# A change to a kernel

A Trainium2 kernel in raw Bass. Each change is traced through the code before it is run; then its result is given, and at the end why.

## The inputs

From the reference program:

~~~python
kernel_name = 'mk_seq_postln_d2_jaxref_r8_3eb74a'
~~~

The reference program's inputs, by name, type and shape:

~~~text
L0_attn_x: float32 [2, 512, 256]
L0_attn_w_q: float32 [256, 256]
L0_attn_b_q: float32 [256]
L0_attn_w_k: float32 [256, 256]
L0_attn_b_k: float32 [256]
L0_attn_w_v: float32 [256, 256]
L0_attn_b_v: float32 [256]
L0_attn_w_g: float32 [256, 256]
L0_attn_b_g: float32 [256]
L0_attn_w_o: float32 [256, 256]
L0_attn_b_o: float32 [256]
L0_attn_gn_weight: float32 [256]
L0_attn_gn_bias: float32 [256]
L0_ffn_w1: float32 [704, 256]
L0_ffn_w2: float32 [704, 256]
L0_ffn_w3: float32 [256, 704]
L1_attn_Wq: float32 [16, 256, 16]
L1_attn_bq: float32 [16, 16]
L1_attn_Wk: float32 [16, 256, 16]
L1_attn_bk: float32 [16, 16]
L1_attn_Wv: float32 [16, 256, 16]
L1_attn_bv: float32 [16, 16]
L1_attn_Wo: float32 [256, 256]
L1_attn_bo: float32 [256]
L1_ffn_W_router: float32 [8, 256]
L1_ffn_W_sgate: float32 [1, 256]
L1_ffn_Ws_gate_up: float32 [256, 1408]
L1_ffn_Ws_down: float32 [704, 256]
L1_ffn_We_gate_up: float32 [8, 256, 352]
L1_ffn_We_down: float32 [8, 176, 256]
~~~

## The kernel

This version passes the check below. Parts that the changes do not touch are left out, as marked.

~~~python
import concourse.bass as bass
from concourse import mybir
from contextlib import ExitStack
import numpy as np
P = 128
D = 256
KD = D // P
NT = 8
NB = 2
TB = NT // NB
RH, RD = 8, 32
AH, AD = 16, 16
F0 = 704
FM = 6
NE, FE, FS = 8, 176, 704
# ... lines 16 to 19 left out
EPS = 1e-5
# ... lines 21 to 24 left out
SA = 16.0
SW = 64.0
UN = 1.0 / (SA * SW)
W_QKVG = 0
W_O0 = W_QKVG + KD * 4 * D
# ... lines 30 to 36 left out
W_TOT = W_ROUT + KD * NR
# ... lines 38 to 50 stand in the diff
    rest = [("wo", W_O0, 2 * KD * D, 1024), ("wqkv1", W_QKV1, KD * 3 * D, 768), ("wup", W_UP, KD * 2 * HID, STAGE),
            ("wdown", None, (HK - 1) * D, 1024), ("wtail", W_TAIL, D + KD * NR, STAGE)]
    for name, first, n, step in rest:
# ... lines 54 to 56 left out
    return out
# ... lines 58 to 65 stand in the diff
    "rt": "T0.41 D0.25 d0.75", "rc": "A0.42 D1.30", "mu": "T1.80 A0.31 D1.22", "mt": "T1.01 A1.20 D1.10",
# ... lines 67 to 70 left out
LATE = 11
# ... lines 72 to 86 left out
def dependences():
    need = {}
    def add(step, *after):
        need[step] = [x for x in after if x]
# ... lines 91 to 103 stand in the diff
            at(t > 3 and i < TB - 1, ("kv", t - 4)))
        add(("rot", t), ("proj", t), at(t > 1, ("tqk", t - 2)), at(t > 1 and (t - 2) % TB < TB - 1, ("kv", t - 2)))
        add(("tqk", t), ("rot", t), at(t > 2, ("ret", t - 3)))
        for hf in range(2):
# ... lines 108 to 123 stand in the diff
            if layer < 3:
# ... lines 125 to 128 left out
            add(("up", b, m), *(("tx", 0, t) for t in tiles), ("quant", 2), at(m > 1, ("cut", b, m - 2)),
                at(b and m < 2, ("cut", 0, FM - 2 + m)))
# ... lines 131 to 151 left out
        for part, c in ((0, 2), (1, MC - 1), (2, MC - 1)):
# ... lines 153 to 155 left out
def pv_at(n):
    return ("pv", n // (AH // 4 * TB), n // TB % (AH // 4), n % TB)
def engine_times(step):
    out = [(w[0], float(w[1:])) for w in COST[step[0]].split()]
    part = {"mx": lambda: mx_heads(step[2]) * (step[2] + 1) / 6, "se": lambda: se_heads(step[3]) * (TB - step[3]) / 6.4,
            "pv": lambda: (TB - step[3]) * 0.35}.get(step[0])
    if part:
        out = [(e, w * part()) for e, w in out]
# ... lines 164 to 180 stand in the diff
        for x in need[step]:
# ... lines 182 to 186 left out
    for step in reversed(ordered):
# ... lines 188 to 190 left out
    tiles = {("A", i): [i - 9, 0.0] for i in range(RING_A)}
    tiles.update({("B", i): [i - 9, 0.0] for i in range(RING_B)})
    kept = None
    end, tile_of = {}, {}
    landed = [4.1 + 1.6 * i + (1.5 if i > 2 else 0) for i in range(5)]
    left = {step: len(x) for step, x in need.items()}
    ready = [step for step in need if not left[step]]
    while ready:
        best = []
        for step in ready:
# ... lines 201 to 207 stand in the diff
                ring = "B" if step[0] == "mt" and step[2] == 2 else RING_OF[step[0]]
# ... lines 209 to 211 left out
                    fit = [x for x in tiles if x != kept and ring in (x[0], "B")]
# ... lines 213 to 215 left out
        first = min(x[0] for x in best)
        start, step, tile = max((x for x in best if x[0] <= first + SLACK), key=lambda x: (
            span[x[1]] + URGE.get(name_of(x[1]), 0.0) + NUDGE.get(x[1], 0.0), -x[0]))
# ... lines 219 to 233 left out
        for x in after[step]:
            left[x] -= 1
            if not left[x]:
                ready.append(x)
# ... lines 238 to 251 stand in the diff
NTH = occurrences()
LAYER = {"dn": 1, "md": 3}
def psum_places():
    user, done, out = {}, 0, {}
    for step in SCHEDULE:
        if step[0] not in RING_OF:
            continue
        done += 1
        tile, before = TILE_OF[step], None
        if step[0] != "pv" or step[3] == 0:
            before = user.get(tile)
            user[tile] = step
# ... lines 264 to 270 stand in the diff
    source = {"xT": xT, "wqkvg": wqkvg, "wo": wo, "wqkv1": wqkv1, "wup": wup, "wdown": wdown, "wtail": wtail}
    with ExitStack() as ctx:
        def sb(name, shape, dt=f32):
            return ctx.enter_context(nc.sbuf_tensor(name, shape, dt))
        def sem(name):
            return ctx.enter_context(nc.semaphore(name))
        ws = sb("cut_weights", [P, 2, W_TOT], f16)
        stage = sb("stage", [P, NSTAGE, STAGE])
        X = sb("residual", [P, NT, D])
# ... lines 280 to 288 stand in the diff
        veps = sb("ln_var_eps", [P, 4])
        rstd = sb("ln_rstd", [P, 4])
        half = sb("minus_half", [P, RH])
# ... lines 292 to 297 left out
        class Carve:
            def __init__(self, arena):
                self.arena, self.at = arena, 0
            def __call__(self, dims, dt=f32):
# ... lines 302 to 309 left out
                names = "abcdef"[:len(dims)]
# ... lines 311 to 322 stand in the diff
        QKT = cut([3, 4, P])
        PT = cut([2, 2, 2, 2, P])
        TS = cut([TB - 1, D])
# ... lines 326 to 337 stand in the diff
        KT = cut([AH // 2, TB * P], f16)
# ... lines 339 to 342 left out
        cut = Carve(arena2)
# ... lines 344 to 348 left out
        cut.at = work_at
# ... lines 350 to 352 left out
        cut = Carve(arena2)
# ... lines 354 to 366 left out
        def psum16(step):
# ... lines 368 to 370 left out
            return psA[at][:, 0, :].bitcast(f16) if RING_OF[step[0]] == "B" else psA[at][:, :, :].bitcast(f16)
# ... lines 372 to 378 stand in the diff
        bias_head, bias_cut = sem("bias_heads"), sem("bias_cut")
        block_in = sem("block_in")
# ... lines 381 to 387 stand in the diff
            for what in ("ln_var", "ln_rstd", "ln_done", "z_ready", "x_head", "x_rest"))
# ... lines 389 to 395 stand in the diff
        exped, causal, yu = sem("exp_done"), sem("causal_done"), sem("pv_copied")
        v_init = sem("v_columns_set")
# ... lines 398 to 400 left out
        ident = con[:, C_ID:C_ID + P]
# ... lines 402 to 410 left out
        block = ctx.enter_context(nc.Block())
        @block.sync
        def _(sp):
# ... lines 414 to 420 left out
            sp.dma_start(bias_raw[0:2, :], bias_rows.partition_broadcast(2)).then_inc(bias_in, 16)
# ... lines 422 to 428 stand in the diff
            load(4)
            sp.dma_start(raw12, w12.rearrange("(k p) n -> p k n", p=P)).then_inc(raw_in, 16)
# ... lines 431 to 435 left out
            for t in range(NT):
                sp.wait_ge(ln_done[3], NTH[("ln", 3, t)])
                sp.dma_start(out[t * P:(t + 1) * P, :], X[:, t, :]).then_inc(out_done, 16)
            sp.wait_ge(out_done, 16 * NT)
# ... lines 440 to 446 stand in the diff
                last = PLACE[step][2]
                if last is None:
                    return
                if last[0] == "tq":
                    pe.wait_ge(q_up, NTH[last])
                    pe.wait_ge(k_up, NTH[last])
                elif last[0] == "qk":
                    pe.wait_ge(st_rest, NTH[last])
                    pe.wait_ge(qkv_copied, NTH[last])
                elif last[0] == "pv":
                    pe.wait_ge(yu, NTH[("pv", last[1], last[2], TB - 1)] // TB)
                elif last[0] in ("wo", "dn", "md"):
                    layer = LAYER.get(last[0], last[1])
                    pe.wait_ge(z_ready[layer], NTH[("ln", layer, last[-1])])
# ... lines 461 to 467 stand in the diff
                n = len(lhs)
                ins = None
                for k in range(n):
                    if ready:
                        ready(k)
                    for a, b in ((0, 0), (0, 1), (1, 0)):
                        for dst, col in out_of:
                            ins = mm(dst, lhs[k][a], rhs(k, b, col), start=(k == 0 and a == 0 and b == 0),
                                     stop=(bias_at is None and k == n - 1 and a == 1))
                if bias_at is not None:
                    if ready:
                        ready(n)
                    for dst, col in out_of:
                        at = bias_at + col
                        ins = mm(dst, pick16, bias[:, at:at + dst.shape[-1]], start=False, stop=True)
                return ins
            def x_tiles(t):
                return [[XT[:, a, k, t * P:(t + 1) * P] for a in range(2)] for k in range(KD)]
            for step in SCHEDULE:
# ... lines 487 to 490 left out
                if kind == "proj":
# ... lines 492 to 498 left out
                    def weights(k):
                        if k < KD:
                            pe.wait_ge(rest_cut, NTH[("split", 1 + k)])
# ... lines 502 to 509 stand in the diff
                    claim(step)
# ... lines 511 to 521 left out
                elif kind == "kv":
                    t = step[1]
                    pe.wait_ge(rotated, t + 1)
# ... lines 525 to 531 stand in the diff
                    pe.wait_ge(pT, NTH[("sc", t, 1)])
# ... lines 533 to 535 left out
                    if t == 0:
# ... lines 537 to 549 stand in the diff
                    for k in range(KD):
# ... lines 551 to 564 stand in the diff
                    claim(step)
# ... lines 566 to 596 left out
                elif kind == "qk":
# ... lines 598 to 601 left out
                    if (b, i) == (0, 0):
                        pe.wait_ge(rest_cut, NTH[("split", 6)])
# ... lines 604 to 610 stand in the diff
                    pe.wait_ge(qkv_copied, NTH[("qk", b, i)])
# ... lines 612 to 705 left out
        def _(act):
            for step in SCHEDULE:
                kind, n = step[0], NTH[step]
                ps = psum(step) if kind in RING_OF else None
                if kind == "split":
                    i = step[1]
                    name, _, cols, first = PIECES[i]
# ... lines 713 to 725 stand in the diff
                    act.wait_ge(pe_done, PLACE[step][3])
# ... lines 727 to 736 stand in the diff
                    nc.scalar.activation(PT[:, t % 2, hf], ps[:, :, 0:2 * P].rearrange("p s (g q) -> p s g q", g=2),
                                         ACT.Copy).then_inc(sc_copied, 1)
                elif kind == "wsum":
# ... lines 740 to 749 left out
                    for sign, raw, total in parts:
                        nc.scalar.activation(sign, raw, ACT.Sign)
                        ins = nc.scalar.activation(raw, raw, ACT.Abs, accum_out=total)
# ... lines 753 to 762 stand in the diff
                    ins = nc.scalar.activation(QKT[:, t % 3, :, :].rearrange("p a b -> p (a b)"), ps[:, :], ACT.Copy)
# ... lines 764 to 770 stand in the diff
# ... lines 771 to 839 left out
        def _(dve):
# ... lines 841 to 846 left out
            def link(ins):
                dve.wait_ge(dve_order, mark(ins))
            def finished(step):
                dve.wait_ge(pe_done, PLACE[step][3])
# ... lines 851 to 862 left out
            for step in SCHEDULE:
                kind, n = step[0], NTH[step]
                ps = psum(step) if kind in RING_OF else None
                if kind == "split":
                    i = step[1]
                    (head, src), (rest, _) = split_views(i, 0), split_views(i, 1)
# ... lines 869 to 879 stand in the diff
                    t = step[1]
# ... lines 881 to 886 stand in the diff
                                    qk, cos, ALU.mult).then_inc(rot1, 1)
                elif kind == "rot":
# ... lines 889 to 894 stand in the diff
                elif kind == "kv":
# ... lines 896 to 900 left out
                    if c == 0:
# ... lines 902 to 941 stand in the diff
# ... lines 942 to 987 left out
                elif kind == "qk":
# ... lines 989 to 997 left out
                    for w, scale, at in ((0, UN, 32), (1, 4 * UN, 16)):
                        ins = v.scalar_tensor_tensor(ST[:, i, w, :, at:at + 16],
# ... lines 1000 to 1007 left out
                elif kind == "mx":
# ... lines 1009 to 1011 left out
                    v.tensor_reduce(ST[:, i, 0, h0:h0 + n_h, 48].rearrange("p (h s) -> p s h", s=2),
                                    by_row_tile(ps, n_h)[:, :, :, 0:(i + 1) * P], AX.X, ALU.max,
# ... lines 1014 to 1020 stand in the diff
# ... lines 1021 to 1069 left out
        def _(pool):
            g_ = nc.gpsimd
            count = [0]
            def link(ins):
                count[0] += 1
                ins.then_inc(pool_order, 1)
                pool.wait_ge(pool_order, count[0])
# ... lines 1077 to 1081 left out
            for step in SCHEDULE:
                kind, n = step[0], NTH[step]
                if kind == "proj":
                    t = step[1]
                    if t == 0:
                        pool.wait_ge(con_in, 16)
                    if t < TB:
                        dec = con[:, C_DEC:C_DEC + 2 * RH].unsqueeze(2).to_broadcast([P, 2 * RH, RD // 2])
                        for tab, at in ((tab_cos, C_COS), (tab_sin, C_SIN)):
                            at += t * RD // 2
                            ins = g_.tensor_tensor(tab[:, t], con[:, at:at + RD // 2].unsqueeze(1).to_broadcast([P, 2 * RH, RD // 2]),
                                                   dec, ALU.mult)
# ... lines 1094 to 1102 left out
                elif kind == "sc":
                    _, t, hf = step
                    pool.wait_ge(sc_copied, n)
# ... lines 1106 to 1125 stand in the diff
                    r = 2 * (layer % 2) + m % 2
# ... lines 1127 to 1144 left out
def constants():
    gammas = (1.0 - np.exp(np.linspace(np.log(1 / 32), np.log(1 / 64), RH))).astype(np.float32).astype(np.float64)
    con = np.zeros((P, C_TOT))
    part = np.arange(P)
# ... lines 1149 to 1164 stand in the diff
    con16[0, 2 * P:] = -SA
# ... lines 1166 to 1172 left out
def layout(i):
    turn = np.concatenate([np.concatenate([np.arange(0, RD, 2), np.arange(1, RD, 2)]) + h * RD for h in range(RH)])
    x = i["L0_attn_x"].reshape(NT * P, D)
    a = {"xT": tiled(x.T).reshape(P, KD, NB, TB * P).transpose(0, 2, 1, 3).reshape(P, -1), "x": np.ascontiguousarray(x)}
    a["wqkvg"] = tiled(np.concatenate([i["L0_attn_w_q"][:, turn], i["L0_attn_w_k"][:, turn], i["L0_attn_w_v"],
                                       i["L0_attn_w_g"]], 1))
    a["wo"] = np.concatenate([tiled(i["L0_attn_w_o"]), tiled(i["L1_attn_Wo"])], 1)
    a["wqkv1"] = tiled(np.concatenate([i[f"L1_attn_W{c}"].transpose(1, 0, 2).reshape(D, D) for c in "qkv"], 1))
    gate = np.concatenate([i["L1_ffn_We_gate_up"][e, :, :FE] for e in range(NE)] + [i["L1_ffn_Ws_gate_up"][:, :FS]], 1)
    up = np.concatenate([i["L1_ffn_We_gate_up"][e, :, FE:] for e in range(NE)] + [i["L1_ffn_Ws_gate_up"][:, FS:]], 1)
    a["wup"] = tiled(np.stack([gate.reshape(D, MC, MCW), up.reshape(D, MC, MCW)], 2).reshape(D, -1))
    down = np.concatenate([i["L1_ffn_We_down"].reshape(NE * FE, D), i["L1_ffn_Ws_down"]], 0)
    a["wdown"] = tiled(down[:(HK - 1) * P])
    last = np.concatenate([down[(HK - 1) * P:], np.zeros((P - LAST, D), np.float32)], 0)
# ... lines 1187 to 1196 stand in the diff
    import concourse.bacc as _bacc
# ... lines 1198 to 1200 left out
    for name, a in layout({k: np.asarray(v) for k, v in inputs.items()}).items():
        a = np.ascontiguousarray(a)
        arrays[f"in_{name}"] = a
        args.append(nc.dram_tensor(f"in_{name}", a.shape, mybir.dt.from_np(a.dtype), kind="ExternalInput").ap())
# ... lines 1205 to 1208 left out
~~~

## The check

Each version is built for the chip and then run in the instruction-level simulator with its race detector on. The run must end, and the outputs must be finite and agree with the reference within bounds. A version can fail by a data race, a semaphore race, a deadlock, NaN or inf, wrong values, a read of memory that it has not written, or a refusal by the build. The simulator fills memory that was never written with NaN and refuses most reads of bytes that still belong to an earlier tile. The race detector takes semaphore waits and drains, with what follows from them, as order. Queue order serves between TensorE's matmuls and transposes, except in the row-tile case below; on another engine it does not order a compute instruction's write after an earlier compute instruction's read, whatever the distance. It also counts as data races, when nothing orders them, two engines on one PSUM bank and 32-partition quadrant, reads included; two matmuls from different row tiles of one tiling mode into one bank and quadrant; and two Pool instructions in which different Q7 cores both read or both write the same 16 partitions, the cores being counted from each operand's start partition. A wait on an engine's compute instruction covers its earlier compute instructions. Most reads of SBUF or PSUM bytes last written under another tensor's name are refused, padding included.

## Change 1, to the kernel above

~~~diff
--- before.py
+++ after.py
@@ -38,13 +38,13 @@
 STAGE = 1024
 NSTAGE = 3
 C_ID = 0
-C_G128 = C_ID + P
-C_REST = C_G128 + KD
+C_REST = C_ID + P
 C_COS = C_REST + 1
 C_SIN = C_COS + TB * RD // 2
 C_DEC = C_SIN + TB * RD // 2
-C_IOTA = C_DEC + 2 * RH
-C_TOT = C_IOTA + NE
+C_IOTA = C_DEC + TB * 2 * RH
+C_HEAD = C_IOTA + NE
+C_TOT = C_HEAD + P // RD
 def pieces():
     out = [("xT", 0, KD * TB * P, 0), ("wqkvg", 0, 4 * D, W_QKVG), ("wqkvg", 4 * D, 4 * D, W_QKVG + 4 * D),
            ("xT", KD * TB * P, KD * TB * P, TB * P)]
@@ -58,8 +58,9 @@
 PIECES = pieces()
 COST = {
     "split": "A1.07 D1.49", "bias": "A1.23 D1.39", "wsum": "A2.70", "gsum": "T0.07 D1.07", "quant": "D1.50",
-    "proj": "T3.18 A1.00 d0.73 p1.76", "rot": "D0.94", "tqk": "T1.17 A0.50", "sc": "T0.90 A0.50 p0.60",
-    "kv": "T0.49 D1.77", "ret": "T1.60 A0.30 D0.95 d0.80 p4.40", "gn": "D2.35", "ty": "T0.18 A0.30 D0.40",
+    "cen": "D1.15", "pg": "T2.60 A2.50 d1.20", "proj": "T2.25 A0.90 d0.73 p1.76", "rot": "D1.05", "tqk": "T0.60 A0.50",
+    "sc": "T0.90 A0.50 p0.60", "kv": "T0.49 D0.84", "ret": "T0.90 A1.12", "vr": "T0.40 D0.15 p1.80 a0.38",
+    "rx": "T0.25 D0.42", "yg": "D0.70", "yh": "A0.38 D0.45", "ty": "T0.18 A0.30 D0.40",
     "wo": "T0.74 D0.72 d0.66 p0.70", "ln": "D0.29", "tx": "T0.20 A0.30 D0.46", "up": "T1.70 A0.60 D0.67",
     "cut": "A0.50 P2.26", "dn": "T1.09 D0.44 d0.66 p0.79", "qk": "T3.01 A1.79 D1.08", "tq": "T0.90 A1.00 D1.76",
     "mx": "T0.55 D0.96", "tm": "T0.55 A1.76", "se": "T0.31 A0.80 p0.60", "pv": "T1.10 A0.18", "ya": "T0.54 D0.60",
@@ -91,13 +92,17 @@
     def at(condition, step):
         return step if condition else None
     for i, (name, _, _, first) in enumerate(PIECES):
-        add(("split", i), at(i, ("split", i - 1)), at(i > LATE, pv_at(i - LATE - 1) if i - LATE - 1 < 16 else None))
-    add(("bias", 0), ("split", 1))
+        if i in (1, 2):
+            add(("cen", i), at(i > 1, ("cen", 1)))
+        add(("split", i), at(i, ("split", i - 1)), at(i in (1, 2), ("cen", i)), at(i > LATE, pv_at(i - LATE - 1) if i - LATE - 1 < 16 else None))
+    add(("bias", 0), ("cen", 2))
     add(("bias", 1), ("bias", 0), ("split", 4))
     for i in range(3):
         add(("wsum", i), ("split", 4), at(i, ("wsum", i - 1)))
         add(("quant", i), ("gsum",))
     add(("gsum",), ("wsum", 2))
+    for b in range(NB):
+        add(("pg", b), ("split", 3 if b else 2), at(b, ("pg", 0)))
     for t in range(NT):
         b, i = divmod(t, TB)
         add(("proj", t), ("split", 3 if b else 2), ("bias", 0), at(t > 1, ("rot", t - 2)), at(t > 3, ("ret", t - 4)),
@@ -108,16 +113,17 @@
             add(("sc", t, hf), ("tqk", t), at(hf, ("sc", t, 0)), at(t > 1, ("ret", t - 2)))
         if i < TB - 1:
             add(("kv", t), ("rot", t), at(i, ("kv", t - 1)), at(t >= TB, ("ret", TB - 1)))
-        add(("ret", t), ("sc", t, 0), ("sc", t, 1), at(i, ("kv", t - 1)), at(t > 1, ("gn", t - 2)))
-        add(("gn", t), ("ret", t), at(t > 1, ("ty", 0, t - 2)))
-    for layer, mixed in ((0, "gn"), (2, "ya")):
-        for t in range(NT):
-            b, i = divmod(t, TB)
-            if layer:
-                add(("ya", b, i), ("pv", b, AH // 4 - 1, TB - 1), at(t > 1, ("ty", 2, t - 2)))
-            last = ("wo", layer, t - 1) if t else at(layer, ("wo", 0, NT - 1))
-            add(("ty", layer, t), (mixed, b, i) if layer else (mixed, t), last)
-            add(("wo", layer, t), ("ty", layer, t), ("split", 4), at(t > 1, ("ln", layer, t - 2)))
+        add(("ret", t), ("sc", t, 0), ("sc", t, 1), at(i, ("kv", t - 1)), at(t > 1, ("yg", t - 2)))
+        add(("vr", t), ("ret", t), at(t > 1, ("rx", t - 2)))
+        add(("rx", t), ("vr", t), at(t > 1, ("yg", t - 2)))
+        add(("yg", t), ("rx", t), ("pg", b), at(t > 1, ("yh", t - 2)))
+        add(("yh", t), ("yg", t), at(t > 1, ("wo", 0, t - 2)))
+        add(("wo", 0, t), ("yh", t), ("split", 4), at(t > 1, ("ln", 0, t - 2)))
+    for t in range(NT):
+        b, i = divmod(t, TB)
+        add(("ya", b, i), ("pv", b, AH // 4 - 1, TB - 1), at(t > 1, ("ty", t - 2)))
+        add(("ty", t), ("ya", b, i), at(t > 1, ("wo", 2, t - 2)), ("wo", 0, NT - 1))
+        add(("wo", 2, t), ("ty", t), at(t > 1, ("ln", 2, t - 2)))
     for layer, of in enumerate(("wo", "dn", "wo", "md")):
         for t in range(NT):
             add(("ln", layer, t), (of, layer, t) if of == "wo" else (of, t))
@@ -164,17 +170,17 @@
     return out
 def name_of(step):
     kind = step[0]
-    if kind in ("split", "bias", "wsum", "gsum", "quant"):
+    if kind in ("split", "bias", "wsum", "gsum", "quant", "cen"):
         return kind
-    if kind in ("ty", "wo", "ln", "tx"):
+    if kind in ("wo", "ln", "tx"):
         return kind + str(step[1]) + "ab"[step[2] // TB]
-    return kind + "ab"[step[1] if kind in ("up", "cut", "qk", "tq", "mx", "tm", "se", "pv", "ya") else step[1] // TB]
+    return kind + "ab"[step[1] if kind in ("pg", "up", "cut", "qk", "tq", "mx", "tm", "se", "pv", "ya") else step[1] // TB]
 def schedule():
     need = dependences()
     after = {step: [] for step in need}
     last_of_kind = {}
     for step in need:
-        key = step[:2] if step[0] in ("ln", "tx") else step[0]
+        key = step[:2] if step[0] in ("ln", "tx", "wo") else step[0]
         if key in last_of_kind:
             need[step].append(last_of_kind[key])
         last_of_kind[key] = step
@@ -201,7 +207,7 @@
             times = engine_times(step)
             start = max([end[x] - (2.0 if step[0] == "md" and x[0] == "mt" else 0.0) for x in need[step]]
                         + [free[times[0][0]]])
-            if step[0] == "split" and step[1] < len(landed):
+            if step[0] in ("split", "cen") and step[1] < len(landed):
                 start = max(start, landed[step[1]])
             tile = None
             if step[0] in RING_OF:
@@ -238,14 +244,14 @@
     assert len(order) == len(need)
     return order, tile_of
 RING_A, RING_B = 3, 2
-RING_OF = {"proj": "A", "tqk": "B", "sc": "A", "kv": "B", "ret": "B", "ty": "B", "wo": "B", "tx": "B",
+RING_OF = {"pg": "A", "proj": "A", "tqk": "B", "sc": "A", "kv": "B", "ret": "B", "vr": "B", "rx": "B", "ty": "B", "wo": "B", "tx": "B",
            "gsum": "B", "up": "A", "dn": "B", "qk": "A", "tq": "A", "mx": "A", "tm": "B", "se": "A",
            "pv": "B", "ya": "B", "rt": "B", "mu": "A", "mt": "A", "md": "B"}
 SCHEDULE, TILE_OF = schedule()
 def occurrences():
     seen, out = {}, {}
     for step in SCHEDULE:
-        key = step[:2] if step[0] in ("ln", "tx") else step[0]
+        key = step[:2] if step[0] in ("ln", "tx", "wo") else step[0]
         seen[key] = seen.get(key, 0) + 1
         out[step] = seen[key]
     return out
@@ -264,7 +270,7 @@
         out[step] = (*tile, before, done)
     return out
 PLACE = psum_places()
-def build_two_layers(nc: bass.Bass, xT, x, wqkvg, wo, wqkv1, wup, wdown, wtail, w12, w3, bias_rows, gnorm_rows,
+def build_two_layers(nc: bass.Bass, xT, x, wqkvg, wo, wqkv1, wup, wdown, wtail, w12, w3, bias_rows, gate_cols,
                      consts, consts16, block_decay, out):
     f32, f16, u32 = mybir.dt.float32, mybir.dt.float16, mybir.dt.uint32
     ALU, ACT, AX = mybir.AluOpType, mybir.ActivationFunctionType, mybir.AxisListType
@@ -280,9 +286,9 @@
         XT = sb("x_transposed", [P, 2, KD, NT * P], f16)
         con = sb("constants", [P, C_TOT])
         con16 = sb("constants16", [P, 3 * P], f16)
-        bias = sb("bias_rows", [P, 9 * D], f16)
+        bias = sb("bias_rows", [P, 8 * D], f16)
         Y = sb("y", [P, 2, D])
-        YT = sb("y_transposed", [P, 2, D], f16)
+        YT = sb("y_transposed", [P, 2, 2, D], f16)
         Z = sb("z", [P, 4, D])
         stats = sb("ln_stats", [P, 4, 6])
         mv = sb("ln_mean_var", [P, 4, 2])
@@ -311,12 +317,12 @@
                 return view.rearrange(f"p ({' '.join(names)}) -> p {' '.join(names)}",
                                       **{c: d for c, d in zip(names, dims)})
         cut = Carve(arena1)
-        bias_raw = cut([9 * D])
-        gnorm = cut([2 * D])
+        bias_raw = cut([8 * D])
+        gate_col = cut([4 * KD])
         tab_cos = cut([TB, 2 * RH, RD // 2])
         tab_sin = cut([TB, 2 * RH, RD // 2])
         QK0 = cut([2, 2 * D])
-        VG = cut([4, 2 * D])
+        V0 = cut([4, D])
         ROT = cut([2, 2 * D])
         R1 = cut([2, 2 * D])
         R2 = cut([2, 2 * D])
@@ -326,12 +332,13 @@
         block_g = cut([D])
         ones = cut([P])
         KVM = cut([D])
-        CENT = cut([2, D])
-        SQ = cut([D])
-        GA = cut([2, D])
-        GC = cut([2, D])
-        TH = cut([2, D])
-        gsmall = cut([2, 4, RH])
+        SG = cut([NB, KD, TB * P])
+        TH = cut([KD, TB * P])
+        SQ = cut([2, D])
+        RT = cut([2, D])
+        v_sum = cut([3, RH])
+        head_var = cut([2, RH])
+        head_rstd = cut([2, RH])
         cut = Carve(arena1)
         ST = cut([TB, 2, AH, 64], f16)
         QT = cut([AH // 2, TB * P], f16)
@@ -372,7 +379,7 @@
         pe_done = sem("pe_done")
         piece_in = [sem(f"piece_in{i}") for i in range(len(PIECES))]
         head_cut, rest_cut = sem("head_cut"), sem("rest_cut")
-        con_in, con16_in, bias_in, gnorm_in = (sem(n) for n in ("con_in", "con16_in", "bias_in", "gnorm_in"))
+        con_in, con16_in, bias_in, gate_in = (sem(n) for n in ("con_in", "con16_in", "bias_in", "gate_in"))
         x_in = [sem(f"x_in{b}") for b in range(NB)]
         raw_in = sem("raw_in")
         tables, ready0 = sem("tables_ready"), sem("memsets_done")
@@ -381,7 +388,11 @@
         evac0, rot1, rot2, rotated = sem("qkvg_copied"), sem("rot_first_term"), sem("rot_second_term"), sem("rotated")
         sc_copied = sem("scores_copied")
         qkT, pT, state = sem("qk_transposed"), sem("masked_scores"), sem("state_ready")
-        tanh0, gates, gvar, grstd = sem("gate_tanh"), sem("gates_ready"), sem("gn_var"), sem("gn_rstd")
+        v_centred = sem("v_centred")
+        gate_linear, tanh0, gates = sem("gate_linear"), sem("gate_tanh"), sem("gates_ready")
+        ret_copied, gvar, grstd, rstd_read = sem("retention_copied"), sem("gn_var"), sem("gn_rstd"), sem("gn_rstd_read")
+        rstd_wide = sem("gn_rstd_wide")
+        y0_ready, y0_head, y0_rest = sem("gated_ready"), sem("gated_head"), sem("gated_rest")
         y_ready, y_head, y_rest = sem("y_ready"), sem("y_head"), sem("y_rest")
         ln_var, ln_rstd, ln_done, z_ready, x_head, x_rest = (
             [sem(f"{what}{layer}") for layer in range(4)]
@@ -389,7 +400,6 @@
         sums, quant = sem("weight_sums_ready"), sem("quantized")
         up_tanh, hidden, h_head, h_rest = sem("up_tanh"), sem("hidden"), sem("h_head"), sem("h_rest")
         st_head, st_rest, qkv_copied = sem("stack_heads"), sem("stack_rests"), sem("qkv_copied")
-        centered = sem("centered")
         thresholds, logit_read = sem("thresholds_ready"), sem("logits_read")
         q_up, k_up = sem("q_stack_transposed"), sem("k_stack_transposed")
         maxed, q_max = sem("row_max"), sem("q_max_transposed")
@@ -422,7 +432,7 @@
             load(2)
             sp.dma_start(con[:, :], consts).then_inc(con_in, 16)
             sp.dma_start(con16[:, :], consts16).then_inc(con16_in, 16)
-            sp.dma_start(gnorm, gnorm_rows.partition_broadcast(P)).then_inc(gnorm_in, 16)
+            sp.dma_start(gate_col[:, 0:3 * KD], gate_cols).then_inc(gate_in, 16)
             load(3)
             sp.dma_start(block_g, block_decay).then_inc(block_in, 16)
             sp.dma_start(X[:, 0:TB, :], x[0:TB * P, :].rearrange("(t p) d -> p t d", p=P)).then_inc(x_in[0], 16)
@@ -440,7 +450,8 @@
         @block.tensor
         def _(pe):
             mm = nc.tensor.matmul
-            reader = {"proj": evac0, "tqk": qkT, "sc": sc_copied, "kv": state, "ret": centered, "ty": y_rest,
+            reader = {"pg": gate_linear, "proj": evac0, "tqk": qkT, "sc": sc_copied, "kv": state, "ret": ret_copied,
+                      "vr": gvar, "rx": rstd_read, "ty": y_rest,
                       "gsum": thresholds, "up": hidden, "mx": maxed, "tm": q_max, "se": exped,
                       "ya": y_ready, "rt": logit_read, "mu": mu_h, "mt": mt_rest}
             def claim(step):
@@ -461,7 +472,7 @@
                 elif last[0] == "tx":
                     pe.wait_ge(x_rest[last[1]], NTH[last])
                 elif last[0] == "ya":
-                    pe.wait_ge(y_ready, NTH[("ty", 2, last[1] * TB + last[2])])
+                    pe.wait_ge(y_ready, NTH[("ty", last[1] * TB + last[2])])
                 else:
                     pe.wait_ge(reader[last[0]], NTH[last])
             def cut_product(out_of, lhs, rhs, bias_at=None, ready=None):
@@ -502,8 +513,19 @@
                         else:
                             pe.wait_ge(bias_cut, 1)
                             pe.wait_ge(con16_in, 16)
-                    ins = cut_product([(ps[:, 0, :], 0), (ps[:, 1, :], 512)], x_tiles(t),
-                                      lambda k, b, c: w[:, b, k, c:c + 512], 0, None if t else weights)
+                    ins = cut_product([(ps[:, 0, :], 0), (ps[:, 1, 0:D], 512)], x_tiles(t),
+                                      lambda k, b, c: w[:, b, k, c:c + (D if c else 512)], 0, None if t else weights)
+                elif kind == "pg":
+                    b = step[1]
+                    pe.wait_ge(rest_cut, NTH[("split", 3 if b else 2)])
+                    claim(step)
+                    w = ws[:, :, W_QKVG:W_O0].rearrange("p a (k n) -> p a k n", k=KD)
+                    for g in range(KD):
+                        for k in range(KD):
+                            for a, c in ((0, 0), (0, 1), (1, 0)):
+                                ins = mm(ps[:, g, :], w[:, a, k, 3 * D + g * P:3 * D + (g + 1) * P],
+                                         XT[:, c, k, b * TB * P:(b + 1) * TB * P], start=(k == 0 and a == 0 and c == 0),
+                                         stop=(k == KD - 1 and a == 1))
                 elif kind == "tqk":
                     t = step[1]
                     pe.wait_ge(rotated, t + 1)
@@ -525,7 +547,7 @@
                     claim(step)
                     for g in range(2):
                         ins = mm(ps[:, g * P:(g + 1) * P], ROT[:, t % 2, D + g * P:D + (g + 1) * P],
-                                 VG[:, t % 4, g * P:(g + 1) * P], start=True, stop=True)
+                                 V0[:, t % 4, g * P:(g + 1) * P], start=True, stop=True)
                 elif kind == "ret":
                     t = step[1]
                     c = t % TB
@@ -537,13 +559,27 @@
                         pe.wait_ge(con_in, 16)
                     if c:
                         for g in range(2):
-                            mm(ps[:, g * P:(g + 1) * P], QKT[:, t % 3, g, :], TS[:, c - 1, g * P:(g + 1) * P],
+                            mm(ps[:, g * P:(g + 1) * P], TS[:, c - 1, g * P:(g + 1) * P], QKT[:, t % 3, g, :],
                                start=(g == 0), stop=False, skip_group_check=True)
-                    for h in range(RH):
-                        g, s = divmod(h, 4)
-                        ins = mm(ps[:, h * RD:(h + 1) * RD], PT[:, t % 2, s // 2, s % 2, g, :],
-                                 VG[:, t % 4, h * RD:(h + 1) * RD],
-                                 start=(h == 0 and not c), stop=(h == RH - 1), skip_group_check=True)
+                    for g in range(2):
+                        for s in range(4):
+                            h = 4 * g + s
+                            ins = mm(ps[32 * s:32 * s + 32, g * P:(g + 1) * P], V0[:, t % 4, h * RD:(h + 1) * RD],
+                                     PT[:, t % 2, s // 2, s % 2, g, :], start=(g == 0 and not c), stop=(g == 1),
+                                     skip_group_check=True)
+                elif kind == "vr":
+                    t = step[1]
+                    pe.wait_ge(ret_copied, t + 1)
+                    claim(step)
+                    for g in range(2):
+                        ins = mm(ps[:, 4 * g:4 * g + 4], SQ[:, t % 2, g * P:(g + 1) * P], con[:, C_HEAD:C_HEAD + P // RD],
+                                 start=(g == 0), stop=(g == 1), skip_group_check=True)
+                elif kind == "rx":
+                    t = step[1]
+                    pe.wait_ge(rstd_wide, t + 1)
+                    claim(step)
+                    for g in range(2):
+                        ins = nc.tensor.transpose(ps[:, g * P:(g + 1) * P], SQ[:, t % 2, g * P:(g + 1) * P], ident)
                 elif kind == "ty":
                     pe.wait_ge(y_ready, NTH[step])
                     claim(step)
@@ -551,14 +587,14 @@
                         ins = nc.tensor.transpose(ps[:, k * P:(k + 1) * P], Y[:, NTH[step] % 2, k * P:(k + 1) * P], ident)
                 elif kind == "wo":
                     _, layer, t = step
-                    pe.wait_ge(y_rest, NTH[step])
+                    pe.wait_ge(y_rest if layer else y0_rest, NTH[step])
                     if layer == 0 and t == 0:
                         pe.wait_ge(rest_cut, NTH[("split", 4)])
                     claim(step)
                     first = W_O1 if layer else W_O0
                     w = ws[:, :, first:first + KD * D].rearrange("p a (k n) -> p a k n", k=KD)
-                    ins = cut_product([(ps[:, 0:D], 0)], [[YT[:, a, k * P:(k + 1) * P] for a in range(2)] for k in range(KD)],
-                                      lambda k, b, c: w[:, b, k, :], (8 if layer else 4) * D)
+                    ins = cut_product([(ps[:, 0:D], 0)], [[YT[:, t % 2, a, k * P:(k + 1) * P] for a in range(2)] for k in range(KD)],
+                                      lambda k, b, c: w[:, b, k, :], (7 if layer else 3) * D)
                 elif kind == "tx":
                     _, layer, t = step
                     pe.wait_ge(ln_done[layer], NTH[("ln", layer, t)])
@@ -604,7 +640,7 @@
                         pe.wait_ge(bias_cut, 2)
                     w = ws[:, :, W_QKV1:W_UP].rearrange("p a (k n) -> p a k n", k=KD)
                     ins = cut_product([(ps[:, 0, :], 0), (ps[:, 1, 0:D], 512)], x_tiles(t),
-                                      lambda k, b_, c: w[:, b_, k, c:c + (D if c else 512)], 5 * D)
+                                      lambda k, b_, c: w[:, b_, k, c:c + (D if c else 512)], 4 * D)
                 elif kind == "tq":
                     _, b, i = step
                     pe.wait_ge(st_rest, NTH[("qk", b, i)])
@@ -713,13 +749,15 @@
                     if name == "wdown" and first == 0:
                         act.wait_ge(pe_done, PLACE[("proj", NT - 1)][3])
                     act.wait_ge(piece_in[i], 16)
+                    if i in (1, 2):
+                        act.wait_ge(v_centred, i)
                     dst, src = split_views(i, 0)
                     nc.scalar.activation(dst, src, ACT.Copy, scale=SA if name == "xT" else SW).then_inc(head_cut, 1)
                 elif kind == "bias":
                     if n == 1:
-                        act.wait_ge(bias_in, 16)
+                        act.wait_ge(v_centred, 3)
                         act.wait_ge(ready0, 4)
-                    w = slice(0, 5 * D) if n == 1 else slice(5 * D, 9 * D)
+                    w = slice(0, 4 * D) if n == 1 else slice(4 * D, 8 * D)
                     nc.scalar.activation(bias[0:2, w], bias_raw[0:2, w], ACT.Copy, scale=SW).then_inc(bias_head, 1)
                 elif kind == "proj":
                     t = step[1]
@@ -727,10 +765,22 @@
                     if t >= 2:
                         act.wait_ge(rot1, t - 1)
                         act.wait_ge(rot2, t - 1)
-                    if t >= 4:
-                        act.wait_ge(gates, t - 3)
                     nc.scalar.activation(QK0[:, t % 2], ps[:, 0, :], ACT.Copy, scale=UN)
-                    nc.scalar.activation(VG[:, t % 4], ps[:, 1, :], ACT.Copy, scale=UN).then_inc(evac0, 1)
+                    nc.scalar.activation(V0[:, t % 4], ps[:, 1, 0:D], ACT.Copy, scale=UN).then_inc(evac0, 1)
+                elif kind == "pg":
+                    b = step[1]
+                    act.wait_ge(pe_done, PLACE[step][3])
+                    if b == 0:
+                        act.wait_ge(gate_in, 16)
+                    for g in range(KD):
+                        ins = nc.scalar.activation(SG[:, b, g, :], ps[:, g, :], ACT.Identity, scale=UN,
+                                                   bias=gate_col[:, 2 * KD + g:2 * KD + g + 1])
+                    ins.then_inc(gate_linear, 1)
+                    act.wait_ge(gate_linear, n)
+                    if b:
+                        act.wait_ge(gates, b)
+                    nc.scalar.activation(TH[:, :, :].rearrange("p g t -> p (g t)"), SG[:, b].rearrange("p g t -> p (g t)"),
+                                         ACT.Tanh, scale=0.5).then_inc(tanh0, 1)
                 elif kind == "sc":
                     _, t, hf = step
                     act.wait_ge(pe_done, PLACE[step][3])
@@ -753,10 +803,28 @@
                     ins.then_inc(sums, 1)
                 elif kind == "ret":
                     t = step[1]
-                    act.wait_ge(evac0, t + 1)
+                    act.wait_ge(pe_done, PLACE[step][3])
+                    if t == 0:
+                        act.wait_ge(gate_in, 16)
                     if t >= 2:
-                        act.wait_ge(gates, t - 1)
-                    nc.scalar.activation(TH[:, t % 2, :], VG[:, t % 4, D:2 * D], ACT.Tanh, scale=0.5).then_inc(tanh0, 1)
+                        act.wait_ge(rstd_read, t - 1)
+                    nc.scalar.activation(SQ[:, t % 2, :], ps[:, 0:D], ACT.Square)
+                    for g in range(KD):
+                        ins = nc.scalar.activation(RT[:, t % 2, g * P:(g + 1) * P], ps[:, g * P:(g + 1) * P], ACT.Copy,
+                                                   scale=gate_col[:, g:g + 1])
+                    ins.then_inc(ret_copied, 1)
+                elif kind == "vr":
+                    t = step[1]
+                    act.wait_ge(grstd, t + 1)
+                    nc.scalar.activation(SQ[:, t % 2, :].rearrange("p (h d) -> p h d", h=RH),
+                                         head_rstd[:, t % 2].unsqueeze(2).to_broadcast([P, RH, RD]), ACT.Copy)\
+                        .then_inc(rstd_wide, 1)
+                elif kind == "yh":
+                    t = step[1]
+                    act.wait_ge(y0_ready, t + 1)
+                    if t >= 2:
+                        act.wait_ge(pe_done, PLACE[("wo", 0, t - 2)][3])
+                    nc.scalar.activation(YT[:, t % 2, 0, :], Y[:, t % 2, :], ACT.Copy, scale=0.5 * SA).then_inc(y0_head, 1)
                 elif kind == "tqk":
                     t = step[1]
                     act.wait_ge(pe_done, PLACE[step][3])
@@ -764,7 +832,7 @@
                     ins.then_inc(qkT, 1)
                 elif kind == "ty":
                     act.wait_ge(pe_done, PLACE[step][3])
-                    nc.scalar.activation(YT[:, 0, :], ps[:, 0:D], ACT.Copy, scale=SA * (1.0 if step[1] else 0.5)).then_inc(y_head, 1)
+                    nc.scalar.activation(YT[:, step[1] % 2, 0, :], ps[:, 0:D], ACT.Copy, scale=SA).then_inc(y_head, 1)
                 elif kind == "tx":
                     t = step[2]
                     act.wait_ge(pe_done, PLACE[step][3])
@@ -869,11 +937,28 @@
                     dve.wait_ge(head_cut, n)
                     v.scalar_tensor_tensor(rest, src, SA if PIECES[i][0] == "xT" else SW, head,
                                            ALU.mult, ALU.subtract).then_inc(rest_cut, 1)
+                elif kind == "cen":
+                    i = step[1]
+                    dve.wait_ge(piece_in[i], 16)
+                    parts = [(P, stage[:, i % NSTAGE, 2 * D:3 * D], v_sum[:, i - 1])]
+                    if i == 2:
+                        dve.wait_ge(bias_in, 16)
+                        parts.append((2, bias_raw[0:2, 2 * D:3 * D], v_sum[0:2, 2]))
+                    for _, w, total in parts:
+                        ins = v.tensor_reduce(total, w.rearrange("p (h d) -> p h d", h=RH), AX.X, ALU.add)
+                    link(ins)
+                    for _, w, total in parts:
+                        ins = v.tensor_scalar(total, total, -1.0 / RD, None, ALU.mult)
+                    link(ins)
+                    for rows, w, total in parts:
+                        heads = w.rearrange("p (h d) -> p h d", h=RH)
+                        v.tensor_tensor(heads, heads, total.unsqueeze(2).to_broadcast([rows, RH, RD]), ALU.add)\
+                            .then_inc(v_centred, 1)
                 elif kind == "bias":
                     if n == 1:
                         dve.wait_ge(con_in, 16)
                     dve.wait_ge(bias_head, n)
-                    w = slice(0, 5 * D) if n == 1 else slice(5 * D, 9 * D)
+                    w = slice(0, 4 * D) if n == 1 else slice(4 * D, 8 * D)
                     v.scalar_tensor_tensor(bias[0:2, w], bias_raw[0:2, w], con[0:2, C_REST:C_REST + 1], bias[0:2, w],
                                            ALU.mult, ALU.subtract).then_inc(bias_cut, 1)
                 elif kind == "proj":
@@ -881,6 +966,8 @@
                     dve.wait_ge(evac0, t + 1)
                     if t < TB:
                         dve.wait_ge(tables, t + 1)
+                    if t >= 2:
+                        dve.wait_ge(rotated, t - 1)
                     qk = QK0[:, t % 2].rearrange("p (s u j) -> p s u j", u=2, j=RD // 2)
                     cos = tab_cos[:, t % TB].unsqueeze(2).to_broadcast([P, 2 * RH, 2, RD // 2])
                     v.tensor_tensor(R1[:, t % 2].rearrange("p (s u j) -> p s u j", u=2, j=RD // 2),
@@ -889,6 +976,10 @@
                     t = step[1]
                     dve.wait_ge(rot1, t + 1)
                     dve.wait_ge(rot2, t + 1)
+                    if t >= 2:
+                        dve.wait_ge(pe_done, PLACE[("tqk", t - 2)][3])
+                        if (t - 2) % TB < TB - 1:
+                            dve.wait_ge(pe_done, PLACE[("kv", t - 2)][3])
                     a, b, o = (w[:, t % 2].rearrange("p (s u j) -> p s u j", u=2, j=RD // 2) for w in (R1, R2, ROT))
                     v.tensor_tensor(o[:, :, 0], a[:, :, 0], b[:, :, 0], ALU.subtract)
                     v.tensor_tensor(o[:, :, 1], a[:, :, 1], b[:, :, 1], ALU.add).then_inc(rotated, 1)
@@ -902,40 +993,48 @@
                         v.tensor_tensor(TS[:, 0], ps[:, 0:D], block_g, ALU.mult).then_inc(state, 1)
                     else:
                         link(v.tensor_tensor(KVM, ps[:, 0:D], block_g, ALU.mult))
-                        for g in range(2):
-                            w = slice(g * P, (g + 1) * P)
-                            ins = v.scalar_tensor_tensor(TS[:, c, w], TS[:, c - 1, w], con[:, C_G128 + g:C_G128 + g + 1],
-                                                         KVM[:, w], ALU.mult, ALU.add)
-                        ins.then_inc(state, 1)
+                        v.tensor_tensor(TS[:, c], KVM, TS[:, c - 1], ALU.add).then_inc(state, 1)
                     dve.wait_ge(state, n)
-                elif kind == "ret":
+                elif kind == "pg":
+                    b = step[1]
+                    dve.wait_ge(tanh0, n)
+                    v.scalar_tensor_tensor(SG[:, b].rearrange("p g t -> p (g t)"), TH[:, :, :].rearrange("p g t -> p (g t)"),
+                                           1.0, SG[:, b].rearrange("p g t -> p (g t)"), ALU.add, ALU.mult).then_inc(gates, 1)
+                elif kind == "vr":
                     t = step[1]
                     finished(step)
-                    sm = gsmall[:, t % 2]
-                    heads = ps[:, 0:D].rearrange("p (h d) -> p h d", h=RH)
-                    cent = CENT[:, t % 2].rearrange("p (h d) -> p h d", h=RH)
-                    link(v.tensor_reduce(sm[:, 0], heads, AX.X, ALU.add))
-                    link(v.tensor_scalar(sm[:, 1], sm[:, 0], -1.0 / RD, None, ALU.mult))
-                    v.tensor_tensor(cent, heads, sm[:, 1].unsqueeze(2).to_broadcast([P, RH, RD]), ALU.add)\
-                        .then_inc(centered, 1)
-                    dve.wait_ge(centered, n)
-                    link(v.tensor_tensor(SQ, CENT[:, t % 2], CENT[:, t % 2], ALU.mult))
-                    link(v.tensor_reduce(sm[:, 2], SQ.rearrange("p (h d) -> p h d", h=RH), AX.X, ALU.add))
-                    v.tensor_scalar(sm[:, 2], sm[:, 2], 1.0 / RD, EPS, ALU.mult, ALU.add).then_inc(gvar, 1)
-                elif kind == "gn":
-                    t = step[1]
-                    y = Y[:, NTH[("ty", 0, t)] % 2, :]
-                    dve.wait_ge(grstd, n)
-                    dve.wait_ge(gates, n)
-                    link(v.tensor_tensor(y.rearrange("p (h d) -> p h d", h=RH),
-                                         CENT[:, t % 2].rearrange("p (h d) -> p h d", h=RH),
-                                         gsmall[:, t % 2, 3].unsqueeze(2).to_broadcast([P, RH, RD]), ALU.mult))
-                    link(v.tensor_tensor(y, y, GA[:, t % 2], ALU.mult))
-                    v.tensor_tensor(y, y, GC[:, t % 2], ALU.add).then_inc(y_ready, 1)
+                    if t >= 2:
+                        dve.wait_ge(grstd, t - 1)
+                    v.tensor_scalar(head_var[:, t % 2], ps[:, 0:RH], EPS, None, ALU.add).then_inc(gvar, 1)
+                elif kind == "rx":
+                    t = step[1]
+                    finished(step)
+                    if t >= 2:
+                        dve.wait_ge(y0_head, t - 1)
+                        dve.wait_ge(y0_rest, t - 1)
+                    v.tensor_tensor(Y[:, t % 2, :], RT[:, t % 2, :], ps[:, 0:D], ALU.mult).then_inc(rstd_read, 1)
+                elif kind == "yg":
+                    t = step[1]
+                    b, i = divmod(t, TB)
+                    dve.wait_ge(rstd_read, t + 1)
+                    dve.wait_ge(gates, b + 1)
+                    if t == 0:
+                        dve.wait_ge(gate_in, 16)
+                    for g in range(KD):
+                        y = Y[:, t % 2, g * P:(g + 1) * P]
+                        ins = v.scalar_tensor_tensor(y, y, gate_col[:, KD + g:KD + g + 1], SG[:, b, g, i * P:(i + 1) * P],
+                                                     ALU.add, ALU.mult)
+                    ins.then_inc(y0_ready, 1)
+                elif kind == "yh":
+                    t = step[1]
+                    dve.wait_ge(y0_head, t + 1)
+                    v.scalar_tensor_tensor(YT[:, t % 2, 1, :], Y[:, t % 2, :], 0.5 * SA, YT[:, t % 2, 0, :],
+                                           ALU.mult, ALU.subtract).then_inc(y0_rest, 1)
                 elif kind == "ty":
                     finished(step)
                     dve.wait_ge(y_head, n)
-                    v.scalar_tensor_tensor(YT[:, 1, :], ps[:, 0:D], SA * (1.0 if step[1] else 0.5), YT[:, 0, :],
+                    i = step[1] % 2
+                    v.scalar_tensor_tensor(YT[:, i, 1, :], ps[:, 0:D], SA, YT[:, i, 0, :],
                                            ALU.mult, ALU.subtract).then_inc(y_rest, 1)
                 elif kind == "wo":
                     norm_input(step, ps, UN)
@@ -1014,7 +1113,7 @@
                                     negate=True).then_inc(maxed, 1)
                 elif kind == "ya":
                     _, b, i = step
-                    m = NTH[("ty", 2, b * TB + i)]
+                    m = NTH[("ty", b * TB + i)]
                     finished(step)
                     heads = ps[:, :].rearrange("p (h d) -> p h d", h=AH)
                     link(v.reciprocal(rden[:, m % 2].unsqueeze(2), heads[:, :, AD:AD + 1]))
@@ -1106,20 +1205,12 @@
                     part = PT[:, t % 2, hf].rearrange("p s g q -> p (s g) q")
                     g_.affine_select(out=part, in_=part, compare_op=ALU.is_ge, fill=0.0, base=0,
                                      pattern=[[0, 4], [1, P]], channel_multiplier=-1).then_inc(pT, 1)
-                elif kind == "ret":
-                    t = step[1]
-                    if t == 0:
-                        pool.wait_ge(gnorm_in, 16)
-                    pool.wait_ge(tanh0, t + 1)
+                elif kind == "vr":
+                    t = step[1]
+                    pool.wait_ge(gvar, t + 1)
                     if t >= 2:
-                        pool.wait_ge(y_ready, NTH[("ty", 0, t - 2)])
-                    gate = VG[:, t % 4, D:2 * D]
-                    link(g_.tensor_tensor(GC[:, t % 2], TH[:, t % 2], gate, ALU.mult))
-                    link(g_.tensor_tensor(GC[:, t % 2], GC[:, t % 2], gate, ALU.add))
-                    link(g_.tensor_tensor(GA[:, t % 2], GC[:, t % 2], gnorm[:, 0:D], ALU.mult))
-                    g_.tensor_tensor(GC[:, t % 2], GC[:, t % 2], gnorm[:, D:2 * D], ALU.mult).then_inc(gates, 1)
-                    pool.wait_ge(gvar, n)
-                    g_.tensor_tensor(gsmall[:, t % 2, 3], gsmall[:, t % 2, 2], half[:, 0:RH], ALU.pow).then_inc(grstd, 1)
+                        pool.wait_ge(rstd_wide, t - 1)
+                    g_.tensor_tensor(head_rstd[:, t % 2], head_var[:, t % 2], half[:, 0:RH], ALU.pow).then_inc(grstd, 1)
                 elif kind in ("wo", "dn", "md"):
                     layer = LAYER.get(kind, step[1])
                     m = NTH[("ln", layer, step[-1])]
@@ -1149,16 +1240,17 @@
     block = np.zeros((P, D))
     con[:, C_ID:C_ID + P] = np.eye(P)
     for g in range(2):
-        own = gammas[4 * g + part // RD] ** P
-        block[:, g * P:(g + 1) * P] = own[:, None] * (part[:, None] // RD == part[None, :] // RD)
-        con[:, C_G128 + g] = own
+        block[:, g * P:(g + 1) * P] = part[:, None] // RD == part[None, :] // RD
     thetas = (1.0 / np.float32(10000.0) ** np.linspace(0.0, 1.0, RD // 2, dtype=np.float32)).astype(np.float32)
     for c in range(TB):
         angle = ((c * P + part).astype(np.float32)[:, None] * thetas[None, :]).astype(np.float32).astype(np.float64)
         con[:, C_COS + c * RD // 2:C_COS + (c + 1) * RD // 2] = np.cos(angle)
         con[:, C_SIN + c * RD // 2:C_SIN + (c + 1) * RD // 2] = np.sin(angle)
-    con[:, C_DEC:C_DEC + RH] = gammas[None, :] ** part[:, None]
-    con[:, C_DEC + RH:C_DEC + 2 * RH] = gammas[None, :] ** -part[:, None].astype(np.float64) / np.sqrt(RD)
+    for c in range(TB):
+        at, pos = C_DEC + c * 2 * RH, (c * P + part)[:, None].astype(np.float64)
+        con[:, at:at + RH] = gammas[None, :] ** pos
+        con[:, at + RH:at + 2 * RH] = gammas[None, :] ** -pos / np.sqrt(RD)
+    con[:, C_HEAD:C_TOT] = (part[:, None] // RD == np.arange(P // RD)[None, :]) / RD
     con[:, C_IOTA:C_IOTA + NE] = np.arange(NE)
     con[1:, C_REST] = SW
     con16 = np.zeros((P, 3 * P))
@@ -1187,10 +1279,10 @@
     a["wtail"] = np.concatenate([last, tiled(np.concatenate([i["L1_ffn_W_router"].T, i["L1_ffn_W_sgate"].T], 1))], 1)
     a["w12"] = np.concatenate([i["L0_ffn_w1"].T, i["L0_ffn_w2"].T], 1)
     a["w3"] = np.ascontiguousarray(i["L0_ffn_w3"].T)
-    a["bias_rows"] = np.concatenate([i["L0_attn_b_q"][turn], i["L0_attn_b_k"][turn], i["L0_attn_b_v"], i["L0_attn_b_g"],
+    a["bias_rows"] = np.concatenate([i["L0_attn_b_q"][turn], i["L0_attn_b_k"][turn], i["L0_attn_b_v"],
                                      i["L0_attn_b_o"], i["L1_attn_bq"].reshape(-1), i["L1_attn_bk"].reshape(-1),
                                      i["L1_attn_bv"].reshape(-1), i["L1_attn_bo"]])
-    a["gnorm_rows"] = np.concatenate([i["L0_attn_gn_weight"], i["L0_attn_gn_bias"]])
+    a["gate_cols"] = np.stack([i[f"L0_attn_{c}"][k * P:(k + 1) * P] for c in ("gn_weight", "gn_bias", "b_g") for k in range(KD)], 1)
     a["consts"], a["consts16"], a["block_decay"] = constants()
     return a
 def kernel(**inputs):
~~~

### Trace

1. Hunks in order.
   - Constants: `C_G128` goes; `C_DEC` grows to `TB * 2 * RH` columns; `C_HEAD` (4 columns) is added.
   - Costs and dependences: `cen`, `pg`, `vr`, `rx`, `yg`, `yh` are added; `gn` and layer 0's `ty` go; `wo` is keyed per layer.
   - Rings: `pg` in A, `vr` and `rx` in B.
   - Buffers: `bias` has 8 rows, `YT` two slots; arena1 takes `gate_col`, `V0`, `SG`, `TH`, `SQ`, `RT`, `v_sum`, `head_var`, `head_rstd`.
   - Semaphores: `v_centred`, `gate_linear`, `ret_copied`, `rstd_read`, `rstd_wide`, `y0_*`, `gate_in`.
   - PE: `proj` is narrower, `pg` new, `ret` transposed, `vr`/`rx` new, `wo` reads `YT[:, t % 2]`.
   - ACT, DVE and Pool: matching bodies; `kv` loses its decay.
   - Host: `block` becomes 0/1, the decay table is per chunk, bias rows lose `b_g`, `gate_cols` is new.

2. Space in arena1, changed carves in floats. Old: 2304+512+2048+512+256+512+512+512+64 = 7232. New: 2048+8+1024+2048+1024+512+512+24+16+16 = 7232. Equal, so the arena is not overrun by these.

3. Does `cen` race with `split`? For i=1, `tensor_reduce`, link, `tensor_scalar`, link, then the in-place add increments `v_centred` to 1. ACT does `act.wait_ge(v_centred, i)`: 1 for piece 1. For i=2 the stage add brings 2 and the bias add 3; ACT waits for 2, then `bias` waits for 3. DVE's own later read in `split` follows `dve.wait_ge(head_cut, n)`, which is after ACT's wait. Columns `2 * D:3 * D` of a wqkvg piece are V. Closed.

4. Bias offsets: rows are q,k,v,o,q1,k1,v1,o1. `wo` uses 3D and 7D, `qk` 4D, `proj` columns 0 to 767. The halves 0:4D and 4D:8D cover all. They agree with the host's concatenation.

5. `pg`: output `ps[:, g, :]` is 512 fp32, one bank. ACT writes SG, increments `gate_linear`, waits for it, then tanh into TH; for b=1 it first waits for `gates` 1, so DVE has finished reading TH. DVE waits for `tanh0`, then forms g(1+tanh(g/2)) in place. `gate_in` precedes the bias read. `claim` waits for `gate_linear`. Closed.

6. `ret` in PSUM. Is an accumulation bit lost? For c=0, head s with g=0 has `start=(g == 0 and not c)`, clearing quadrant s of the bank; g=1 has no start and writes other columns with clear bits, so it overwrites. For c>0 the state product at g=0 clears all four quadrants, g=1 overwrites, and the heads add. The Trainium skill's PSUM page gives this per bank and quadrant. All rows are used (K=128), so the four outputs differ only in column tile, and the quadrants are disjoint. Legal.
   Orientation: `lhsT` TS [k feature, v feature], rhs QKT [k feature, token] gives [v feature, token], matching the V0 by PT products.

7. `vr` and `rx`. ACT writes SQ and RT, and the last Copy increments `ret_copied`. PE takes means of squares with `C_HEAD` (1/RD), 4 columns per g; g=1 finds clear bits. DVE adds EPS, Pool raises to the power, ACT broadcasts `head_rstd` into SQ after `grstd`, which follows `gvar` and so PE's read. PE transposes after `rstd_wide`. For t=2 ACT waits for `rstd_read` 1, i.e. `rx` 0, freeing SQ and RT. For t=2 DVE waits for `grstd` 1 before `head_var[:, 0]`, and Pool for `rstd_wide` 1. For t=7 the values are 6, likewise. Closed.

8. `yg`, `yh`, `wo`. Y at `rx` t=2 waits for `y0_head` and `y0_rest` 1. `yg` waits for `rstd_read` t+1 and `gates` b+1. YT slot t%2 is freed by `act.wait_ge(pe_done, PLACE[("wo", 0, t - 2)][3])`. Layer 0 `wo` t waits for `y0_rest` t+1, since `wo` is now counted per layer. Layer 2 `ty` t comes after `wo` 2, t-2 in PE order, and ACT's `pe_done` wait covers it. The body of `ya` beyond its printed lines is left out.

9. V0, four slots: ACT's `proj` t=4 overwrites slot 0, read by `ret` 0 and `kv` 0. Both precede `proj` 4 in the schedule, hence on PE, and ACT acts on `proj` 4's product. ROT: DVE waits for `tqk` and `kv` t-2. Closed.

10. Decay. Old state: `TS[c]` = `TS[c-1]`*gamma^128 + KV*`block_g`, with `block_g` also holding gamma^128; q carried gamma^part and k gamma^-part. New state: `v.tensor_tensor(TS[:, c], KVM, TS[:, c - 1], ALU.add)` with a 0/1 `block_g`. No decay is left in the state, so q and k must carry absolute positions c*128+part. The host does fill `at, pos = C_DEC + c * 2 * RH, (c * P + part)`. Does the reader index by chunk?

11. The Pool code in `proj`, printed and in no hunk, is `dec = con[:, C_DEC:C_DEC + 2 * RH].unsqueeze(2)`, inside `if t < TB`. Of the columns read, only those at `at += t * RD // 2` move with t, and these are the cosine or sine columns. So t=0,1,2,3 all use chunk 0's 16 columns: gamma^part and gamma^-part. Columns `C_DEC+16` to `C_DEC+63` are read by no printed line.

12. Consequence. Within a tile the offset cancels, so t=0 and t=4 and every intra-tile score are right. For t=1 the state term should carry gamma^(128+q-k) but carries gamma^(q-k). For gamma = 1-1/32, gamma^128 is about 0.017; for 1-1/64, about 0.13. The cross-tile term is therefore about 58 to 7.5 times too large, and more for t=3 against tile 0. Does the group norm hide it? It rescales the sum of the intra and cross terms, so their changed mix changes direction and remains. Values stay finite. Six of eight tiles are wrong, and the error reaches `out` through the residual and the later layers.

13. Ranking: the printed synchronisation, shapes and space hold; the one certain fault is the chunk decay index, on every schedule. The forecast is a run that ends with finite but wrong values.

Verdict before the run: it gives wrong values (chance of passing: 4 in 100).

### Result

The version deadlocked.

~~~text
DeadlockException: Deadlock detected!
simulate(): machine quiescent with 7 timeline(s) still parked — deadlock:
  Core 0: DVE waits for ACT, ACT waits for PL, PL waits for DVE.
  Core 0: DVE is stuck at I-4647 (EventSemaphore, just before kernel.py:1015): gated_head (Sem154) is 4 and must be >= 5. ACT I-3796 (Activation, kernel.py:827) would add 1, but comes 3 instructions after I-3791, where ACT is stuck; 3 more instructions would add to it.
  Core 0: ACT is stuck at I-3791 (Activation, kernel.py:819): gn_rstd (Sem150) is 7 and must be >= 8. PL I-5979 (TensorTensor, kernel.py:1213) would add 1, but comes 1 instruction after I-5978, where PL is stuck.
  Core 0: PL is stuck at I-5978 (EventSemaphore, just before kernel.py:1213): gn_var (Sem149) is 7 and must be >= 8. DVE I-4651 (TensorScalarPtr, kernel.py:1008) would add 1, but comes 3 instructions after I-4647, where DVE is stuck.
  Core 0: SP is stuck at I-82 (DMACopy, kernel.py:428): rest_cut (Sem123) is 8 and must be >= 9. DVE I-4670 (TensorScalarPtr, kernel.py:938) would add 1, but comes 13 instructions after I-4647, where DVE is stuck; 12 more instructions would add to it.
  Core 0: PE is stuck at I-709 (EventSemaphore, just before kernel.py:582): gn_rstd_wide (Sem152) is 7 and must be >= 8. ACT I-3791 (Activation, kernel.py:819) would add 1, but ACT is stuck at it.
~~~

## Trying a fix

DVE stands in `rx` 6, which waits for `y0_head` (`gated_head`) 5, that is `yh` 4. ACT has `yh` 4 only after `vr` 7, where it waits for `grstd` (`gn_rstd`) 8. Pool needs `gvar` (`gn_var`) 8 from DVE's `vr` 7, which follows `rx` 6. The schedule thus holds `rx` 6, `vr` 7, `yh` 4. It may, because the added line gives `rx` t only `("yg", t - 2)`, while the body refills `Y[:, t % 2, :]` and rightly waits for `y0_head` and `y0_rest`, both from `yh` t-2. SP and PE are only behind this ring. The repair has to put `yh` t-2 into `rx`'s dependences; dropping the waits would expose Y. Separately, steps 10 to 12 hold: Pool's `dec` needs the chunk offset.

~~~diff
--- before.py
+++ after.py
@@ -116,5 +116,5 @@
         add(("ret", t), ("sc", t, 0), ("sc", t, 1), at(i, ("kv", t - 1)), at(t > 1, ("yg", t - 2)))
         add(("vr", t), ("ret", t), at(t > 1, ("rx", t - 2)))
-        add(("rx", t), ("vr", t), at(t > 1, ("yg", t - 2)))
+        add(("rx", t), ("vr", t), at(t > 1, ("yh", t - 2)))
         add(("yg", t), ("rx", t), ("pg", b), at(t > 1, ("yh", t - 2)))
         add(("yh", t), ("yg", t), at(t > 1, ("wo", 0, t - 2)))
@@ -1186,5 +1186,5 @@
                         pool.wait_ge(con_in, 16)
                     if t < TB:
-                        dec = con[:, C_DEC:C_DEC + 2 * RH].unsqueeze(2).to_broadcast([P, 2 * RH, RD // 2])
+                        dec = con[:, C_DEC + t * 2 * RH:C_DEC + (t + 1) * 2 * RH].unsqueeze(2).to_broadcast([P, 2 * RH, RD // 2])
                         for tab, at in ((tab_cos, C_COS), (tab_sin, C_SIN)):
                             at += t * RD // 2
~~~

Every schedule now places `yh` t-2 before `rx` t, so the wait points backwards, and no cycle arises since `yh` t-2 needs only `yg` t-2 and `wo` t-4. Each chunk reads its own 16 decay columns, which restores the cross-tile weights; gamma^-511 is about 1e7, safe in fp32. No count or space changes. The risk is a reordered schedule meeting left-out waits or arena1 reuse, which the deadlock hid. Chance of passing: 77 in 100.

The patched version passed the check.

The run confirms that the two hunks together pass; neither ran alone, and the patched version was not run on a chip. The first hunk cures the deadlock and gives up nothing, since the body of `rx` already waited for `yh` t-2. `rx` t has not "only" `("yg", t - 2)`: `("vr", t)` and `rx` t-1 stand there too. `yh` t-2 does not need "only" `yg` t-2 and `wo` t-4: `need[step].append(last_of_kind[key])` adds `yh` t-3.

## Why change 1 failed

The rule follows from the code: PE, ACT, DVE and Pool each work through `SCHEDULE` in order, so a wait on another of these engines' steps cannot close such a ring when that step comes earlier in `SCHEDULE`, and only a required predecessor comes earlier in every schedule. Before the change, `gn` wrote Y and carried `at(t > 1, ("ty", 0, t - 2))`.

A chip would hang too (not run): the Trainium skill's architecture page gives each engine its own instruction stream, synchronised only by semaphores, and its page on hangs names an unsatisfiable set of waits as a cause.

The trace in hindsight. Step 8 stopped short: "Y at `rx` t=2 waits for `y0_head` and `y0_rest` 1" is true of the code, but it served only as a hazard check on Y. Step 1 listed the dependence hunk, yet no step compared its edges with the new waits. Splitting `gn` moved the first Y write to `rx` and left the reuse edge on `yg`.

Step 13's claim that the printed synchronisation holds is therefore false as regards progress, and so is its forecast of a run that ends. The decay index was not the only fault in the schedule that was built.

Steps 10 to 12 found a second fault in the code, the unindexed `C_DEC` slice, which the patched version also mends. The hang came first, so no run showed the predicted wrong values. The sum of 7232 and the factors 0.017 and 0.13 recount correctly.

To carry over. When a step of a generated schedule is split and a buffer's write moves to an earlier part, compare each semaphore wait in the new body with that step's dependence list: a wait on a step that is not a required predecessor can be emitted ahead of its own increment and close a cycle over in-order queues.
